# A change to a kernel

A Trainium2 kernel in raw Bass. Each change is traced through the code before it is run; then its result is given, and at the end why.

## The inputs

From the reference program:

~~~python
kernel_name = 'mk_adaln_ffn_d2_seqx_r8_d4e09d'
~~~

The reference program's inputs, by name, type and shape:

~~~text
x: float32 [4, 256, 256]
cond_2048: float32 [4, 256]
L0_cond_W_ih: float32 [256, 768]
L0_cond_W_hh: float32 [256, 768]
L0_cond_b_ih: float32 [768]
L0_cond_b_hh: float32 [768]
L0_ffn_router_w: float32 [256, 8]
L0_ffn_gate_up_w: float32 [8, 256, 256]
L0_ffn_down_w: float32 [8, 128, 256]
L0_ffn_shared_gate_w: float32 [256, 128]
L0_ffn_shared_up_w: float32 [256, 128]
L0_ffn_shared_down_w: float32 [128, 256]
L1_cond_b: float32 [256]
L1_ffn_router_w: float32 [8, 256]
L1_ffn_down_w: float32 [8, 16, 256]
L1_ffn_up_w: float32 [8, 256, 16]
~~~

## The kernel

This version passes the check below.

~~~python
from contextlib import ExitStack
import concourse.bass as bass
from concourse import mybir
F32 = mybir.dt.float32
ALU = mybir.AluOpType
ACT = mybir.ActivationFunctionType
AX = mybir.AxisListType
P = 128
B = 4
D = 256
T = 256
HALVES = D // P
STEPS = P // B
CHUNKS = T // STEPS
G3 = 3 * D
HB = HALVES * B
QUADS = 4
QF = P // QUADS
BLOCK = HALVES * QF
E0, I0 = 8, 128
E1, I1 = 8, 16
UNITS = E0 + 1
TAPS = 4
CARRY = (TAPS - 1) * B
def build(nc, x_c, small_d, bias_d, w_ih_d, w_hh_d, r0_d, gu_d, dn_d, sg_d, su_d, sd_d, r1_d, d1_d, u1_d, out_c):
    with ExitStack() as ctx:
        def sb(name, shape, dt=F32):
            return ctx.enter_context(nc.sbuf_tensor(name, shape, dt))
        def bank(name, shape):
            return ctx.enter_context(nc.psum_tensor(name, shape, F32))
        def sem(name):
            return ctx.enter_context(nc.semaphore(name))
        w_ih = sb("w_ih", [P, HALVES, G3])
        w_hh = sb("w_hh", [P, HALVES, G3])
        gate_up = sb("gate_up", [P, UNITS, HALVES, 2 * I0])
        down = sb("down", [P, UNITS, D])
        router0 = sb("router0", [P, HALVES, E0])
        proj1 = sb("proj1", [P, HALVES, E1 * I1 + E1])
        up1 = sb("up1", [P, D])
        ident = sb("ident", [P, P])
        ones = sb("ones", [P, HALVES, P])
        z_bias_rows = sb("z_bias_rows", [1, 2, D])
        z_bias = sb("z_bias", [1, D])
        r_bias = sb("r_bias", [P, HALVES])
        small = sb("small", [P, HALVES, B + 5])
        cond = small[:, :, 0:B]
        b_in, b_hn, conv_b, b_ir, b_hr = (small[:, :, B + i] for i in range(5))
        table_warm = sb("table_warm", [P, 1])
        before = sb("before", [P, E0, E0])
        hid = [sb(f"hid{i}", [P, 3 * HB + 2]) for i in range(2)]
        turned_r = sb("turned_r", [P, BLOCK])
        r_arg = sb("r_arg", [P, HALVES, B])
        z_rows = sb("z_rows", [P, BLOCK])
        cand_mul = sb("cand_mul", [P, 4 * HB])
        cand_in = sb("cand_in", [P, (STEPS - 1) * 4 * HB + 4 * BLOCK])
        cand_out = sb("cand_out", [P, 4 * HB])
        upd_mul = sb("upd_mul", [P, 3 * BLOCK])
        gi_z = sb("gi_z", [P, D])
        gi_r = sb("gi_r", [P, HALVES, STEPS, B])
        hist = sb("hist", [P, HALVES, P])
        moe0_x = sb("moe0_x", [P, HALVES, P])
        x_pre = sb("x_pre", [P, HALVES, P])
        x_res = sb("x_res", [P, HALVES, P])
        x1 = sb("x1", [P, HALVES, CARRY + P])
        logits0 = sb("logits0", [P, E0])
        sig0 = sb("sig0", [P, E0])
        pairs = sb("pairs", [P, E0, 2, E0])
        rank = sb("rank", [P, E0])
        probs = sb("probs", [P, E0])
        sig_gate = sb("sig_gate", [P, I0])
        act_gate = sb("act_gate", [P, I0])
        hidden0 = [sb(f"hidden0_{i}", [P, I0]) for i in range(2)]
        hidden0_c = [sb(f"hidden0_c_{i}", [P, P]) for i in range(2)]
        y = sb("y", [P, HALVES, P])
        hx1 = sb("hx1", [P, E1 * I1 + E1])
        top1 = sb("top1", [P, 1])
        neg_top1 = sb("neg_top1", [P, 1])
        sig_up = sb("sig_up", [P, E1])
        sig_dn = sb("sig_dn", [P, E1])
        expd = sb("expd", [P, E1])
        total = sb("total", [P, 1])
        chosen = sb("chosen", [P, E1])
        gate1 = sb("gate1", [P, E1])
        sig_hx = sb("sig_hx", [P, E1 * I1])
        act1 = sb("act1", [P, E1 * I1])
        gated1 = sb("gated1", [P, E1 * I1])
        gated1_c = sb("gated1_c", [P, P])
        out_sb = sb("out_sb", [P, HALVES, P])
        ps_r = bank("ps_r", [P, 512])
        ps_hn = bank("ps_hn", [P, 512])
        ps_z = bank("ps_z", [P, 512])
        ps_gi = bank("ps_gi", [P, 512])
        ps_gu = bank("ps_gu", [P, 512])
        ps_t = bank("ps_t", [P, 512])
        ps_moe0 = bank("ps_moe0", [P, 512])
        ps_moe1 = bank("ps_moe1", [P, 512])
        loaded_gru = sem("loaded_gru")
        loaded_in = sem("loaded_in")
        loaded_small = sem("loaded_small")
        loaded_moe = sem("loaded_moe")
        pool_const = sem("pool_const")
        cleared = sem("cleared")
        biases_ready = sem("biases_ready")
        masks_ready = sem("masks_ready")
        x_pre_loaded = sem("x_pre_loaded")
        x_res_loaded = sem("x_res_loaded")
        stored = sem("stored")
        h_ready = sem("h_ready")
        r_summed = sem("r_summed")
        hn_summed = sem("hn_summed")
        z_summed = sem("z_summed")
        r_turned = sem("r_turned")
        r_arg_ready = sem("r_arg_ready")
        z_rows_ready = sem("z_rows_ready")
        cand_parts = sem("cand_parts")
        arg_ready = sem("arg_ready")
        upd_parts = sem("upd_parts")
        hist_kept = sem("hist_kept")
        gi_used = sem("gi_used")
        gi_summed = sem("gi_summed")
        gi_z_ready = sem("gi_z_ready")
        gi_r_ready = sem("gi_r_ready")
        in_summed = sem("in_summed")
        in_ready = sem("in_ready")
        moe0_x_ready = sem("moe0_x_ready")
        logits0_summed = sem("logits0_summed")
        logits0_ready = sem("logits0_ready")
        sig0_ready = sem("sig0_ready")
        rank0_step = sem("rank0_step")
        gu_summed = sem("gu_summed")
        sig_gate_ready = sem("sig_gate_ready")
        act_gate_ready = sem("act_gate_ready")
        hidden0_ready = sem("hidden0_ready")
        hidden0_turned = sem("hidden0_turned")
        hidden0_c_ready = sem("hidden0_c_ready")
        down_summed = sem("down_summed")
        x1_ready = sem("x1_ready")
        conv_step = sem("conv_step")
        proj1_summed = sem("proj1_summed")
        hx1_ready = sem("hx1_ready")
        top1_ready = sem("top1_ready")
        exp_ready = sem("exp_ready")
        rank1_step = sem("rank1_step")
        soft_step = sem("soft_step")
        sig_hx_ready = sem("sig_hx_ready")
        act1_ready = sem("act1_ready")
        gated1_ready = sem("gated1_ready")
        gated1_turned = sem("gated1_turned")
        gated1_c_ready = sem("gated1_c_ready")
        moe1_summed = sem("moe1_summed")
        out_ready = sem("out_ready")
        carried = sem("carried")
        WARM_UPS = 5
        SMALL_LOADS, MOE_LOADS = 2, 9
        CLEARS, BIASES, POOL_CONSTS = 10, 2 + HALVES, 5
        CONV_OPS = HALVES * TAPS
        TAIL_BANKS = 4
        RANK_OPS = 4
        RANK1_OPS = 3
        SOFT_OPS = 6
        def gate_cols(w, k, gate, quad):
            cols = w[:, k, gate * D:(gate + 1) * D] if k is not None else w[:, gate * D:(gate + 1) * D]
            return cols.rearrange("p (c q f) -> p c q f", c=HALVES, q=QUADS)[:, :, quad, :]
        def gate_out(ps, quad):
            return ps[QF * quad:QF * quad + B, 0:BLOCK].rearrange("p (c f) -> p c f", c=HALVES)
        def slot(buf, slots, i):
            return buf.rearrange("p (b c n) -> p c b n", c=HALVES, n=slots)[:, :, :, i]
        def hid_cols(i, k=None):
            h = slot(hid[i % 2][:, 2:2 + 3 * HB], 3, 0)
            return h if k is None else h[:, k, :]
        def turned_slot(buf, slots, i):
            return buf.rearrange("p (f c n) -> p c f n", c=HALVES, n=slots)[:, :, :, i]
        def halves_of(block):
            return block.rearrange("p (c f) -> p c f", c=HALVES)
        def step_slots(i, half):
            steps = cand_in[:, 0:STEPS * 4 * HB].rearrange("p (s b c n) -> p s b c n", s=STEPS, b=B, c=HALVES)
            return steps[:, :, :, half, i]
        def runs_after(n, least):
            return not isinstance(n, int) or n >= least
        FIRST_LOOP, LAST_LOOP = 2, CHUNKS - 2
        def iterations(eng, run):
            run(0, gru=True, pre=True, moe0=False, moe1=False)
            run(1, gru=True, pre=True, moe0=True, moe1=False)
            with eng.Fori(FIRST_LOOP, LAST_LOOP + 1) as c:
                run(c, gru=True, pre=True, moe0=True, moe1=True)
            run(CHUNKS - 1, gru=True, pre=False, moe0=True, moe1=True)
            run(CHUNKS, gru=False, pre=False, moe0=True, moe1=True)
            run(CHUNKS + 1, gru=False, pre=False, moe0=False, moe1=True)
        def turn_at(gru):
            return 3 if gru else 8
        def down_at(gru):
            return 5 if gru else 11
        TAIL_STEPS = 3 * (UNITS - 1) + down_at(False) + 1
        def gu_bank(u, gru):
            return ps_gu if gru else (ps_gu, ps_z, ps_r, ps_hn)[u % TAIL_BANKS]
        def moe1_step(s, moe0, gru):
            return s - 6 if moe0 and not gru else s
        def turned_bank(u, gru):
            return ps_t if gru or u % 2 == 0 else ps_gi
        def rank0_at(gru):
            return 2 if gru else 1
        def unit_of(s, at):
            u, rest = divmod(s - at, 3)
            return u if rest == 0 and 0 <= u < UNITS else None
        block = ctx.enter_context(nc.Block())
        @block.sync
        def _(sp):
            sp.dma_start(small[:, :, :], small_d).then_inc(loaded_small, 16)
            sp.dma_start(z_bias_rows[:, :, :], bias_d).then_inc(loaded_small, 16)
            sp.dma_start(x_pre[:, :, :], x_c[0].rearrange("p (c t) -> p c t", c=HALVES)).then_inc(x_pre_loaded, 16)
            sp.dma_start(w_ih[:, :, :], w_ih_d).then_inc(loaded_in, 16)
            sp.dma_start(w_hh[:, :, :], w_hh_d).then_inc(loaded_gru, 16)
            def run(c, gru, pre, moe0, moe1):
                if pre:
                    sp.wait_ge(in_summed, c + 1)
                    sp.dma_start(x_pre[:, :, :], x_c[c + 1].rearrange("p (c t) -> p c t", c=HALVES))\
                      .then_inc(x_pre_loaded, 16)
                if isinstance(c, int) and c == 0:
                    sp.dma_start(gate_up[:, 1:UNITS, :, :], gu_d).then_inc(loaded_moe, 16)
                    sp.dma_start(down[:, 1:UNITS, :], dn_d).then_inc(loaded_moe, 16)
                    sp.dma_start(router0[:, :, :], r0_d).then_inc(loaded_moe, 16)
                    sp.dma_start(gate_up[:, 0, :, 0:I0], sg_d).then_inc(loaded_moe, 16)
                    sp.dma_start(gate_up[:, 0, :, I0:2 * I0], su_d).then_inc(loaded_moe, 16)
                    sp.dma_start(down[:, 0, :], sd_d).then_inc(loaded_moe, 16)
                    sp.dma_start(proj1[:, :, 0:E1 * I1], d1_d).then_inc(loaded_moe, 16)
                    sp.dma_start(proj1[:, :, E1 * I1:E1 * I1 + E1], r1_d).then_inc(loaded_moe, 16)
                    sp.dma_start(up1[:, :], u1_d).then_inc(loaded_moe, 16)
                if moe0:
                    if runs_after(c, 2):
                        sp.wait_ge(x1_ready, c - 1)
                    sp.dma_start(x_res[:, :, :], x_c[c - 1].rearrange("p (c t) -> p c t", c=HALVES))\
                      .then_inc(x_res_loaded, 16)
                if moe1:
                    sp.wait_ge(out_ready, c - 1)
                    sp.dma_start(out_c[c - 2].rearrange("p (c t) -> p c t", c=HALVES), out_sb[:, :, :])\
                      .then_inc(stored, 16)
            iterations(sp, run)
            sp.wait_ge(stored, 16 * CHUNKS)
        @block.gpsimd
        def _(pool):
            nc.gpsimd.memset(ident[:, :], 0.0).then_inc(pool_const, 1)
            nc.gpsimd.memset(before[:, :, :], 1.0).then_inc(pool_const, 1)
            nc.gpsimd.memset(ones[:, :, :], 1.0).then_inc(pool_const, 1)
            pool.wait_ge(pool_const, 3)
            nc.gpsimd.affine_select(out=ident[:, :], in_=ident[:, :], compare_op=ALU.not_equal, fill=1.0, base=0,
                                    pattern=[[-1, P]], channel_multiplier=1).then_inc(pool_const, 1)
            nc.gpsimd.affine_select(out=before[:, :, :], in_=before[:, :, :], compare_op=ALU.is_gt, fill=0.0, base=0,
                                    pattern=[[1, E0], [-1, E0]], channel_multiplier=0).then_inc(pool_const, 1)
            def run(c, gru, pre, moe0, moe1):
                if not gru:
                    return
                for s in range(STEPS):
                    pool.wait_ge(h_ready, STEPS * c + s + 2)
                    nc.gpsimd.tensor_tensor(hist[:, :, B * s:B * s + B], hid_cols(s + 1), ones[:, :, 0:B], ALU.mult)\
                      .then_inc(hist_kept, 1)
                if isinstance(c, int) and c == CHUNKS - 1:
                    return
                if runs_after(c, 1):
                    pool.wait_ge(gu_summed, UNITS * c)
                pool.wait_ge(hist_kept, STEPS * (c + 1))
                nc.gpsimd.tensor_tensor(moe0_x[:, :, :], hist[:, :, :], ones[:, :, :], ALU.mult)\
                  .then_inc(moe0_x_ready, 1)
                pool.wait_ge(moe0_x_ready, c + 1)
            iterations(pool, run)
        @block.scalar
        def _(act):
            def copy_gi_z(q):
                act.wait_ge(gi_summed, q + 1)
                if runs_after(q, 1):
                    act.wait_ge(gi_used, q)
                nc.scalar.activation(gi_z[:, :], ps_gi[:, 0:D], ACT.Copy).then_inc(gi_z_ready, 1)
            def place_gi_r(q):
                for half in range(HALVES):
                    nc.scalar.activation(
                        gi_r[:, half, :, :],
                        ps_gi[:, D + half * P:D + (half + 1) * P].rearrange("p (s b) -> p s b", b=B),
                        ACT.Identity, bias=r_bias[:, half:half + 1]).then_inc(gi_r_ready, 1)
            def place_in(q):
                act.wait_ge(in_summed, q + 1)
                for half in range(HALVES):
                    nc.scalar.activation(step_slots(2, half),
                                         ps_moe1[:, half * P:(half + 1) * P].rearrange("p (s b) -> p s b", b=B),
                                         ACT.Identity, bias=b_in[:, half:half + 1]).then_inc(in_ready, 1)
            act.wait_ge(biases_ready, BIASES)
            nc.scalar.activation(table_warm[:, :], b_in[:, 0:1], ACT.Sigmoid)
            copy_gi_z(0)
            place_gi_r(0)
            place_in(0)
            def gru_step(c, s):
                n = STEPS * c + s
                act.wait_ge(r_arg_ready, n + 1)
                nc.scalar.activation(slot(cand_mul[:, :], 4, 2), r_arg[:, :, :], ACT.Sigmoid).then_inc(cand_parts, 1)
                act.wait_ge(z_summed, n + 1)
                nc.scalar.activation(z_rows[:, :], ps_z[:, 0:BLOCK], ACT.Sigmoid).then_inc(z_rows_ready, 1)
                act.wait_ge(arg_ready, n + 1)
                four_in = cand_out[:, :].rearrange("p (j four) -> p j four", four=4)[:, :, 2:4]
                trip_out = hid[s % 2][:, 2:2 + 3 * HB].rearrange("p (j three) -> p j three", three=3)[:, :, 1:3]
                nc.scalar.activation(trip_out, four_in, ACT.Tanh, scale=-1.0).then_inc(upd_parts, 1)
            def run(c, gru, pre, moe0, moe1):
                for s in range(STEPS if gru else TAIL_STEPS):
                    if gru:
                        gru_step(c, s)
                    if moe0:
                        q = c - 1
                        if s == rank0_at(gru):
                            act.wait_ge(logits0_ready, q + 1)
                            nc.scalar.activation(sig0[:, :], logits0[:, :], ACT.Sigmoid).then_inc(sig0_ready, 1)
                        u = unit_of(s, 1)
                        if u is not None:
                            n = UNITS * q + u
                            act.wait_ge(gu_summed, n + 1)
                            if u == 0:
                                if runs_after(q, 1):
                                    act.wait_ge(hidden0_ready, n)
                                nc.scalar.activation(sig_gate[:, :], gu_bank(u, gru)[:, 0:I0], ACT.Sigmoid)\
                                  .then_inc(sig_gate_ready, 1)
                            else:
                                act.wait_ge(hidden0_ready, n)
                                if u == 1:
                                    act.wait_ge(rank0_step, RANK_OPS * (q + 1))
                                nc.scalar.activation(sig_gate[:, :], gu_bank(u, gru)[:, 0:I0], ACT.Sigmoid,
                                                     scale=probs[:, u - 1:u]).then_inc(sig_gate_ready, 1)
                        u = unit_of(s, turn_at(gru))
                        if u is not None:
                            n = UNITS * q + u
                            act.wait_ge(hidden0_turned, n + 1)
                            free = n if gru or u == 0 else n - 1
                            if runs_after(free, 1):
                                act.wait_ge(down_summed, free)
                            nc.scalar.activation(hidden0_c[u % 2][:, :], turned_bank(u, gru)[:, 0:P], ACT.Copy)\
                              .then_inc(hidden0_c_ready, 1)
                    if moe1:
                        q = c - 2
                        step = moe1_step(s, moe0, gru)
                        if step == 13:
                            act.wait_ge(top1_ready, 2 * (q + 1))
                            nc.scalar.activation(sig_up[:, :], hx1[:, E1 * I1:E1 * I1 + E1], ACT.Sigmoid,
                                                 bias=neg_top1[:, 0:1]).then_inc(exp_ready, 1)
                            nc.scalar.activation(sig_dn[:, :], hx1[:, E1 * I1:E1 * I1 + E1], ACT.Sigmoid,
                                                 bias=top1[:, 0:1], scale=-1.0).then_inc(exp_ready, 1)
                            nc.scalar.activation(sig_hx[:, :], hx1[:, 0:E1 * I1], ACT.Sigmoid).then_inc(sig_hx_ready, 1)
                        if step == 19:
                            act.wait_ge(gated1_turned, q + 1)
                            nc.scalar.activation(gated1_c[:, :], ps_moe1[:, D:D + P], ACT.Copy).then_inc(gated1_c_ready, 1)
                    if pre:
                        if s == STEPS - 2:
                            copy_gi_z(c + 1)
                        if s == STEPS - 1:
                            place_gi_r(c + 1)
                            place_in(c + 1)
            iterations(act, run)
        @block.vector
        def _(dve):
            for part in (ps_r[:, 0:BLOCK], ps_hn[:, 0:BLOCK], ps_z[:, 0:BLOCK], cand_mul[:, :], upd_mul[:, 0:3 * HB], hid[0][:, :], hid[1][:, :], x1[:, :, 0:CARRY]):
                nc.vector.memset(part, 0.0).then_inc(cleared, 1)
            for half in range(HALVES):
                nc.vector.memset(step_slots(3, half), 0.0).then_inc(cleared, 1)
            dve.wait_ge(loaded_small, 16 * SMALL_LOADS)
            nc.vector.tensor_tensor(z_bias[:, :], z_bias_rows[:, 0, :], z_bias_rows[:, 1, :], ALU.add)\
              .then_inc(biases_ready, 1)
            nc.vector.tensor_tensor(r_bias[:, :], b_ir, b_hr, ALU.add).then_inc(biases_ready, 1)
            dve.wait_ge(cleared, CLEARS)
            nc.vector.memset(slot(cand_mul[:, :], 4, 1), 1.0).then_inc(masks_ready, 1)
            nc.vector.memset(slot(cand_mul[:, :], 4, 3), -1.0).then_inc(masks_ready, 1)
            nc.vector.memset(slot(upd_mul[:, 0:3 * HB], 3, 1), 1.0).then_inc(masks_ready, 1)
            nc.vector.tensor_copy(hid_cols(0), cond).then_inc(h_ready, 1)
            for half in range(HALVES):
                nc.vector.tensor_copy(step_slots(0, half), b_hn[:, half:half + 1, None].to_broadcast([P, STEPS, B]))\
                  .then_inc(biases_ready, 1)
            dve.wait_ge(biases_ready, BIASES)
            dve.wait_ge(masks_ready, 3)
            dve.wait_ge(pool_const, POOL_CONSTS)
            def turn_rh(c, n, s):
                dve.wait_ge(r_summed, n + 1)
                nc.vector.transpose(turned_r[:, :], ps_r[:, 0:BLOCK]).then_inc(r_turned, 1)
                if s == 0:
                    dve.wait_ge(gi_r_ready, HALVES * (c + 1))
                dve.wait_ge(r_turned, n + 1)
                nc.vector.tensor_tensor(r_arg[:, :, :], halves_of(turned_r[:, :])[:, :, 0:B], gi_r[:, :, s, :], ALU.add)\
                  .then_inc(r_arg_ready, 1)
                dve.wait_ge(hn_summed, n + 1)
                nc.vector.transpose(turned_slot(cand_in[:, 4 * HB * s:4 * HB * s + 4 * BLOCK], 4, 1),
                                    halves_of(ps_hn[:, 0:BLOCK])).then_inc(cand_parts, 1)
            def candidate(c, n, s):
                dve.wait_ge(cand_parts, 2 * (n + 1))
                if s == 0:
                    dve.wait_ge(in_ready, HALVES * (c + 1))
                nc.vector.tensor_tensor_scan(cand_out[:, :], cand_mul[:, :], cand_in[:, 4 * HB * s:4 * HB * (s + 1)],
                                             0.0, ALU.mult, ALU.add).then_inc(arg_ready, 1)
            def turn_z(n):
                dve.wait_ge(z_rows_ready, n + 1)
                nc.vector.transpose(turned_slot(upd_mul[:, :], 3, 2), halves_of(z_rows[:, :])).then_inc(upd_parts, 1)
            def update(n, s):
                dve.wait_ge(upd_parts, 2 * (n + 1))
                if runs_after(n, 2):
                    dve.wait_ge(hist_kept, n - 1)
                nc.vector.tensor_tensor_scan(hid[(s + 1) % 2][:, 0:3 * HB], upd_mul[:, 0:3 * HB],
                                             hid[s % 2][:, 2:2 + 3 * HB], 0.0, ALU.mult, ALU.add).then_inc(h_ready, 1)
            def compare(values, which, op):
                at_j = values[:, None, :].to_broadcast([P, E0, E0])
                at_e = values[:, :, None].to_broadcast([P, E0, E0])
                return nc.vector.tensor_tensor(pairs[:, :, which, :], at_j, at_e, op)
            def unit_hidden(q, u, gru):
                n = UNITS * q + u
                ps_unit = gu_bank(u, gru)
                dve.wait_ge(sig_gate_ready, n + 1)
                if u == 0:
                    nc.vector.tensor_tensor(act_gate[:, :], ps_unit[:, 0:I0], sig_gate[:, :], ALU.mult)\
                      .then_inc(act_gate_ready, 1)
                else:
                    nc.vector.scalar_tensor_tensor(act_gate[:, :], ps_unit[:, 0:I0], probs[:, u - 1:u], sig_gate[:, :],
                                                   ALU.mult, ALU.mult).then_inc(act_gate_ready, 1)
                dve.wait_ge(act_gate_ready, n + 1)
                turned_units = n if gru or u == 0 else n - 1
                if runs_after(turned_units, 1):
                    dve.wait_ge(hidden0_turned, turned_units)
                if u == 0:
                    nc.vector.tensor_tensor(hidden0[u % 2][:, :], ps_unit[:, I0:2 * I0], act_gate[:, :], ALU.mult)\
                      .then_inc(hidden0_ready, 1)
                else:
                    nc.vector.scalar_tensor_tensor(hidden0[u % 2][:, :], ps_unit[:, I0:2 * I0], probs[:, u - 1:u],
                                                   act_gate[:, :], ALU.mult, ALU.mult).then_inc(hidden0_ready, 1)
            def moe0_part(q, s, gru):
                if s == rank0_at(gru):
                    dve.wait_ge(logits0_summed, q + 1)
                    nc.vector.tensor_copy(logits0[:, :], ps_t[:, 0:E0]).then_inc(logits0_ready, 1)
                if s == rank0_at(gru) + 1:
                    dve.wait_ge(logits0_ready, q + 1)
                    compare(logits0, 0, ALU.is_gt)
                    compare(logits0, 1, ALU.is_equal).then_inc(rank0_step, 1)
                    dve.wait_ge(rank0_step, RANK_OPS * q + 1)
                    nc.vector.tensor_tensor(pairs[:, :, 1, :], pairs[:, :, 1, :], before[:, :, :], ALU.mult)\
                      .then_inc(rank0_step, 1)
                if s == rank0_at(gru) + 2:
                    dve.wait_ge(rank0_step, RANK_OPS * q + 2)
                    nc.vector.tensor_reduce(rank[:, :], pairs[:, :, :, :], AX.XY, ALU.add).then_inc(rank0_step, 1)
                    dve.wait_ge(rank0_step, RANK_OPS * q + 3)
                    dve.wait_ge(sig0_ready, q + 1)
                    nc.vector.scalar_tensor_tensor(probs[:, :], rank[:, :], 1.5, sig0[:, :], ALU.is_lt, ALU.mult)\
                      .then_inc(rank0_step, 1)
                u = unit_of(s, 2)
                if u is not None:
                    unit_hidden(q, u, gru)
                if s == (STEPS - 2 if gru else TAIL_STEPS - 1):
                    dve.wait_ge(down_summed, UNITS * (q + 1))
                    dve.wait_ge(x_res_loaded, 16 * (q + 1))
                    if runs_after(q, 1):
                        dve.wait_ge(carried, q)
                    nc.vector.tensor_tensor(x1[:, :, CARRY:CARRY + P],
                                            ps_moe0[:, 0:D].rearrange("p (c t) -> p c t", c=HALVES), x_res[:, :, :],
                                            ALU.add).then_inc(x1_ready, 1)
            def conv(q, tap):
                for half in range(HALVES):
                    src = x1[:, half, B * tap:B * tap + P]
                    w = cond[:, half, tap:tap + 1]
                    if tap == 0:
                        if runs_after(q, 1):
                            dve.wait_ge(proj1_summed, q)
                        nc.vector.tensor_scalar(y[:, half, :], src, w, conv_b[:, half:half + 1], ALU.mult, ALU.add)\
                          .then_inc(conv_step, 1)
                    else:
                        dve.wait_ge(conv_step, CONV_OPS * q + HALVES * (tap - 1) + half + 1)
                        nc.vector.scalar_tensor_tensor(y[:, half, :], src, w, y[:, half, :], ALU.mult, ALU.add)\
                          .then_inc(conv_step, 1)
            def moe1_part(q, s):
                if s == 0:
                    dve.wait_ge(x1_ready, q + 1)
                if s in (0, 1, 6, 7):
                    conv(q, (0, 1, 6, 7).index(s))
                logits = hx1[:, E1 * I1:E1 * I1 + E1]
                if s == 12:
                    dve.wait_ge(proj1_summed, q + 1)
                    nc.vector.tensor_copy(hx1[:, :], ps_moe1[:, 0:E1 * I1 + E1]).then_inc(hx1_ready, 1)
                    dve.wait_ge(hx1_ready, q + 1)
                    nc.vector.tensor_reduce(top1[:, :], logits, AX.X, ALU.max).then_inc(top1_ready, 1)
                    compare(logits, 0, ALU.is_gt)
                    dve.wait_ge(top1_ready, 2 * q + 1)
                    nc.vector.tensor_scalar(neg_top1[:, :], top1[:, :], -1.0, None, ALU.mult).then_inc(top1_ready, 1)
                if s == 13:
                    compare(logits, 1, ALU.is_equal).then_inc(rank1_step, 1)
                    dve.wait_ge(rank1_step, RANK1_OPS * q + 1)
                    nc.vector.tensor_tensor(pairs[:, :, 1, :], pairs[:, :, 1, :], before[:, :, :], ALU.mult)\
                      .then_inc(rank1_step, 1)
                if s == 15:
                    dve.wait_ge(exp_ready, 2 * (q + 1))
                    nc.vector.reciprocal(sig_dn[:, :], sig_dn[:, :]).then_inc(soft_step, 1)
                    dve.wait_ge(rank1_step, RANK1_OPS * q + 2)
                    nc.vector.tensor_reduce(rank[:, :], pairs[:, :, :, :], AX.XY, ALU.add).then_inc(rank1_step, 1)
                    dve.wait_ge(soft_step, SOFT_OPS * q + 1)
                    nc.vector.tensor_tensor(expd[:, :], sig_up[:, :], sig_dn[:, :], ALU.mult).then_inc(soft_step, 1)
                    dve.wait_ge(soft_step, SOFT_OPS * q + 2)
                    nc.vector.tensor_reduce(total[:, :], expd[:, :], AX.X, ALU.add).then_inc(soft_step, 1)
                if s == 16:
                    dve.wait_ge(rank1_step, RANK1_OPS * (q + 1))
                    nc.vector.scalar_tensor_tensor(chosen[:, :], rank[:, :], 1.5, expd[:, :], ALU.is_lt, ALU.mult)\
                      .then_inc(soft_step, 1)
                    dve.wait_ge(soft_step, SOFT_OPS * q + 3)
                    nc.vector.reciprocal(total[:, :], total[:, :]).then_inc(soft_step, 1)
                    dve.wait_ge(sig_hx_ready, q + 1)
                    nc.vector.tensor_tensor(act1[:, :], hx1[:, 0:E1 * I1], sig_hx[:, :], ALU.mult)\
                      .then_inc(act1_ready, 1)
                    dve.wait_ge(soft_step, SOFT_OPS * q + 5)
                    nc.vector.tensor_scalar(gate1[:, :], chosen[:, :], total[:, 0:1], None, ALU.mult)\
                      .then_inc(soft_step, 1)
                if s == 18:
                    dve.wait_ge(act1_ready, q + 1)
                    dve.wait_ge(soft_step, SOFT_OPS * (q + 1))
                    nc.vector.tensor_tensor(gated1[:, :].rearrange("p (e i) -> p e i", e=E1),
                                            act1[:, :].rearrange("p (e i) -> p e i", e=E1),
                                            gate1[:, :, None].to_broadcast([P, E1, I1]), ALU.mult)\
                      .then_inc(gated1_ready, 1)
                if s == 24:
                    dve.wait_ge(moe1_summed, q + 1)
                    if runs_after(q, 1):
                        dve.wait_ge(stored, 16 * q)
                    nc.vector.tensor_tensor(out_sb[:, :, :], ps_moe1[:, 0:D].rearrange("p (c t) -> p c t", c=HALVES),
                                            x1[:, :, CARRY:CARRY + P], ALU.add).then_inc(out_ready, 1)
                if s == 25:
                    nc.vector.tensor_copy(x1[:, :, 0:CARRY], x1[:, :, P:P + CARRY]).then_inc(carried, 1)
            def run(c, gru, pre, moe0, moe1):
                for s in range(STEPS if gru else TAIL_STEPS):
                    if gru:
                        n = STEPS * c + s
                        turn_rh(c, n, s)
                        candidate(c, n, s)
                        turn_z(n)
                        update(n, s)
                    if moe0:
                        moe0_part(c - 1, s, gru)
                    if moe1:
                        moe1_part(c - 2, moe1_step(s, moe0, gru))
            iterations(dve, run)
        @block.tensor
        def _(pe):
            def input_z(q, s):
                n = STEPS * q + s
                if s == 0:
                    pe.wait_ge(gi_z_ready, q + 1)
                if runs_after(n, 1):
                    pe.wait_ge(z_rows_ready, n)
                for quad in range(QUADS):
                    last = nc.tensor.matmul(gate_out(ps_z, quad), ident[:, B * s:B * s + B],
                                            gate_cols(gi_z, None, 0, quad), start=True, stop=False,
                                            skip_group_check=True)
                if s == STEPS - 1:
                    last.then_inc(gi_used, 1)
            def gru_step(c, s):
                n = STEPS * c + s
                pe.wait_ge(h_ready, n + 1)
                for ps, gate, summed in ((ps_r, 0, r_summed), (ps_hn, 2, hn_summed), (ps_z, 1, z_summed)):
                    for k in range(HALVES):
                        for quad in range(QUADS):
                            last = nc.tensor.matmul(gate_out(ps, quad), hid_cols(s, k), gate_cols(w_hh, k, gate, quad),
                                                    start=(gate != 1 and k == 0), stop=(k == HALVES - 1),
                                                    skip_group_check=True)
                    last.then_inc(summed, 1)
            COLS = D // P
            PRE_PARTS = COLS + HALVES * COLS + HALVES * HALVES
            def pre_rz(q, j):
                if j == 0:
                    if runs_after(q, 1):
                        pe.wait_ge(gi_z_ready, q)
                        pe.wait_ge(gi_r_ready, HALVES * q)
                if j == COLS:
                    pe.wait_ge(x_pre_loaded, 16 * (q + 1))
                k, col = j // COLS - 1, j % COLS
                if k < 0:
                    nc.tensor.matmul(ps_gi[:, P * col:P * (col + 1)], ones[0:1, 0, :], z_bias[0:1, P * col:P * (col + 1)],
                                     start=(col == 0), stop=False, skip_group_check=True)
                elif k < HALVES:
                    nc.tensor.matmul(ps_gi[:, P * col:P * (col + 1)], x_pre[:, k, :],
                                     w_ih[:, k, D + P * col:D + P * (col + 1)], start=False, stop=(k == HALVES - 1),
                                     skip_group_check=True)
                else:
                    half, k = divmod(j - COLS - HALVES * COLS, HALVES)
                    last = nc.tensor.matmul(ps_gi[:, D + half * P:D + (half + 1) * P],
                                            w_ih[:, k, half * P:(half + 1) * P], x_pre[:, k, :], start=False,
                                            stop=(k == HALVES - 1), skip_group_check=True)
                if j == PRE_PARTS - 1:
                    last.then_inc(gi_summed, 1)
            def pre_in(q, j, moe1_done):
                half, k = j // HALVES, j % HALVES
                if j == 0:
                    if runs_after(q, 1):
                        pe.wait_ge(in_ready, HALVES * q)
                    if moe1_done is not None:
                        pe.wait_ge(out_ready, moe1_done)
                last = nc.tensor.matmul(ps_moe1[:, half * P:(half + 1) * P],
                                        w_ih[:, k, 2 * D + half * P:2 * D + (half + 1) * P], x_pre[:, k, :],
                                        start=(j == 0), stop=(k == HALVES - 1), skip_group_check=True)
                if j == 2 * HALVES - 1:
                    last.then_inc(in_summed, 1)
            def moe0_logits(q, x):
                if runs_after(q, 1):
                    pe.wait_ge(hidden0_c_ready, UNITS * q)
                for k in range(HALVES):
                    last = nc.tensor.matmul(ps_t[:, 0:E0], x[:, k, :], router0[:, k, :], start=(k == 0),
                                            stop=(k == HALVES - 1))
                last.then_inc(logits0_summed, 1)
            def moe0_part(q, s, gru):
                x = moe0_x if gru else hist
                if s == 0 and gru:
                    pe.wait_ge(moe0_x_ready, q + 1)
                elif s == 0:
                    pe.wait_ge(hist_kept, T)
                    moe0_logits(q, x)
                u = unit_of(s, 0)
                if u is not None:
                    n = UNITS * q + u - (0 if gru else TAIL_BANKS - 1)
                    if runs_after(n, 1):
                        pe.wait_ge(hidden0_ready, n)
                    nc.tensor.matmul(gu_bank(u, gru)[:, 0:2 * I0], x[:, 0, :], gate_up[:, u, 0, :], start=True,
                                     stop=False)
                u = unit_of(s, 1)
                if u is not None:
                    last = nc.tensor.matmul(gu_bank(u, gru)[:, 0:2 * I0], x[:, 1, :], gate_up[:, u, 1, :],
                                            start=False, stop=True)
                    last.then_inc(gu_summed, 1)
                if s == 2 and gru:
                    moe0_logits(q, x)
                u = unit_of(s, turn_at(gru))
                if u is not None:
                    n = UNITS * q + u
                    pe.wait_ge(hidden0_ready, n + 1)
                    if u == 0:
                        pe.wait_ge(logits0_ready, q + 1)
                    else:
                        pe.wait_ge(hidden0_c_ready, n if gru else n - 1)
                    nc.tensor.transpose(turned_bank(u, gru)[:, 0:P], hidden0[u % 2][:, :], ident[:, :]).then_inc(hidden0_turned, 1)
                u = unit_of(s, down_at(gru))
                if u is not None:
                    n = UNITS * q + u
                    pe.wait_ge(hidden0_c_ready, n + 1)
                    if u == 0 and runs_after(q, 1):
                        pe.wait_ge(x1_ready, q)
                    for half in range(HALVES):
                        last = nc.tensor.matmul(ps_moe0[:, half * P:(half + 1) * P],
                                                down[:, u, half * P:(half + 1) * P], hidden0_c[u % 2][:, :],
                                                start=(u == 0 and half == 0), stop=(u == UNITS - 1),
                                                skip_group_check=True)
                    last.then_inc(down_summed, 1)
            def moe1_part(q, s):
                if s in (8, 10):
                    k = (8, 10).index(s)
                    if k == 0:
                        pe.wait_ge(conv_step, CONV_OPS * (q + 1))
                        placed = min(q + 3, CHUNKS) if isinstance(q, int) else q + 3
                        pe.wait_ge(in_ready, HALVES * placed)
                        if runs_after(q, 1):
                            pe.wait_ge(out_ready, q)
                    last = nc.tensor.matmul(ps_moe1[:, 0:E1 * I1 + E1], y[:, k, :], proj1[:, k, :], start=(k == 0),
                                            stop=(k == HALVES - 1))
                    if k == HALVES - 1:
                        last.then_inc(proj1_summed, 1)
                if s == 19:
                    pe.wait_ge(gated1_ready, q + 1)
                    pe.wait_ge(hx1_ready, q + 1)
                    nc.tensor.transpose(ps_moe1[:, D:D + P], gated1[:, :], ident[:, :]).then_inc(gated1_turned, 1)
                if s in (20, 22):
                    half = (20, 22).index(s)
                    if half == 0:
                        pe.wait_ge(gated1_c_ready, q + 1)
                    last = nc.tensor.matmul(ps_moe1[:, half * P:(half + 1) * P], up1[:, half * P:(half + 1) * P],
                                            gated1_c[:, :], start=(half == 0), stop=True, skip_group_check=True)
                    if half == HALVES - 1:
                        last.then_inc(moe1_summed, 1)
            RZ_AT = (1, 2, 4, 5, 7, 11, 13, 14, 16, 17)
            IN_AT = (27, 27, 28, 28)
            def pre_part(q, s, moe1_done):
                for j, at in enumerate(RZ_AT):
                    if at == s:
                        pre_rz(q, j)
                for j, at in enumerate(IN_AT):
                    if at == s:
                        pre_in(q, j, moe1_done)
            LONE_WARM_UPS = {7: 6, 18: 7}
            def keep_warm(blocks=2, bank=ps_gu):
                nc.tensor.matmul(bank[:, 0:P * blocks], ident[:, :], ones[:, 0:blocks, :], start=True, stop=True)
            def run(c, gru, pre, moe0, moe1):
                if isinstance(c, int) and c == 1:
                    pe.wait_ge(loaded_moe, 16 * MOE_LOADS)
                for s in range(STEPS if gru else TAIL_STEPS):
                    if gru:
                        gru_step(c, s)
                    if moe0:
                        moe0_part(c - 1, s, gru)
                    if moe1:
                        moe1_part(c - 2, moe1_step(s, moe0, gru))
                    if pre:
                        pre_part(c + 1, s, c - 1 if moe1 else None)
                    if gru and (moe0 or s not in IN_AT) and (s >= STEPS - 2 or not moe0):
                        keep_warm()
                    elif gru and not pre and (s in RZ_AT or s in IN_AT):
                        pe.wait_ge(gi_r_ready, HALVES * CHUNKS)
                        keep_warm(1, ps_gi)
                    if not moe0 and not gru and s in LONE_WARM_UPS:
                        for _ in range(LONE_WARM_UPS[s]):
                            keep_warm()
                    if gru and s < STEPS - 1:
                        input_z(c, s + 1)
                    elif pre:
                        input_z(c + 1, 0)
            pe.wait_ge(pool_const, POOL_CONSTS)
            for _ in range(WARM_UPS):
                keep_warm()
            pe.wait_ge(biases_ready, BIASES)
            pe.wait_ge(cleared, CLEARS)
            for j in range(COLS):
                pre_rz(0, j)
            pe.wait_ge(loaded_in, 16)
            for j in range(COLS, PRE_PARTS):
                pre_rz(0, j)
            for j in range(2 * HALVES):
                pre_in(0, j, None)
            input_z(0, 0)
            pe.wait_ge(loaded_gru, 16)
            iterations(pe, run)
def kernel(x, cond_2048, L0_cond_W_ih, L0_cond_W_hh, L0_cond_b_ih, L0_cond_b_hh, L0_ffn_router_w, L0_ffn_gate_up_w,
           L0_ffn_down_w, L0_ffn_shared_gate_w, L0_ffn_shared_up_w, L0_ffn_shared_down_w, L1_cond_b, L1_ffn_router_w,
           L1_ffn_down_w, L1_ffn_up_w):
    import numpy as np
    import concourse.bacc as bacc
    from concourse.bass_utils import run_bass_kernel_spmd
    def halves(w):
        w = np.asarray(w)
        return w.reshape((HALVES, P) + w.shape[1:]).swapaxes(0, 1)
    chunked = np.asarray(x).reshape(B, CHUNKS, STEPS, HALVES, P).transpose(1, 4, 3, 2, 0)
    arrays = {
        "x_c": chunked.reshape(CHUNKS, P, D),
        "small": np.concatenate([halves(np.asarray(cond_2048).T)] + [
            halves(np.asarray(v))[:, :, None]
            for v in (L0_cond_b_ih[2 * D:], L0_cond_b_hh[2 * D:], L1_cond_b, L0_cond_b_ih[:D], L0_cond_b_hh[:D])], axis=2),
        "bias": np.stack([np.asarray(L0_cond_b_ih)[D:2 * D], np.asarray(L0_cond_b_hh)[D:2 * D]])[None],
        "w_ih": halves(L0_cond_W_ih),
        "w_hh": halves(L0_cond_W_hh),
        "r0": halves(L0_ffn_router_w),
        "gu": np.asarray(L0_ffn_gate_up_w).reshape(E0, HALVES, P, 2 * I0).transpose(2, 0, 1, 3),
        "dn": np.asarray(L0_ffn_down_w).transpose(1, 0, 2),
        "sg": halves(L0_ffn_shared_gate_w),
        "su": halves(L0_ffn_shared_up_w),
        "sd": np.asarray(L0_ffn_shared_down_w),
        "r1": halves(np.asarray(L1_ffn_router_w).T),
        "d1": halves(np.asarray(L1_ffn_down_w).transpose(2, 0, 1).reshape(D, E1 * I1)),
        "u1": np.asarray(L1_ffn_up_w).transpose(0, 2, 1).reshape(E1 * I1, D),
    }
    arrays = {f"in_{name}": np.ascontiguousarray(a) for name, a in arrays.items()}
    nc = bacc.Bacc("TRN2", target_bir_lowering=False, num_devices=1)
    args = [nc.dram_tensor(name, a.shape, mybir.dt.from_np(a.dtype), kind="ExternalInput").ap()
            for name, a in arrays.items()]
    out = nc.dram_tensor("out_c", (CHUNKS, P, D), F32, kind="ExternalOutput").ap()
    build(nc, *args, out)
    got = run_bass_kernel_spmd(nc, [arrays], core_ids=[0]).results[0]["out_c"]
    return got.reshape(CHUNKS, P, HALVES, STEPS, B).transpose(4, 0, 3, 2, 1).reshape(B, T, D)
~~~

## The check

Each version is built for the chip and then run in the instruction-level simulator with its race detector on. The run must end, and the outputs must be finite and agree with the reference within bounds. A version can fail by a data race, a semaphore race, a deadlock, NaN or inf, wrong values, a read of memory that it has not written, or a refusal by the build. The simulator fills memory that was never written with NaN and refuses most reads of bytes that still belong to an earlier tile.

## Change 1, to the kernel above

~~~diff
--- before.py
+++ after.py
@@ -67,8 +67,8 @@
         pairs = sb("pairs", [P, E0, 2, E0])
         rank = sb("rank", [P, E0])
         probs = sb("probs", [P, E0])
-        sig_gate = sb("sig_gate", [P, I0])
-        act_gate = sb("act_gate", [P, I0])
+        sig_gate = [sb(f"sig_gate{i}", [P, I0]) for i in range(2)]
+        act_gate = [sb(f"act_gate{i}", [P, I0]) for i in range(2)]
         hidden0 = [sb(f"hidden0_{i}", [P, I0]) for i in range(2)]
         hidden0_c = [sb(f"hidden0_c_{i}", [P, P]) for i in range(2)]
         y = sb("y", [P, HALVES, P])
@@ -187,9 +187,9 @@
             run(CHUNKS, gru=False, pre=False, moe0=True, moe1=True)
             run(CHUNKS + 1, gru=False, pre=False, moe0=False, moe1=True)
         def turn_at(gru):
-            return 3 if gru else 8
+            return 3 if gru else 5
         def down_at(gru):
-            return 5 if gru else 11
+            return 5 if gru else 8
         TAIL_STEPS = 3 * (UNITS - 1) + down_at(False) + 1
         def gu_bank(u, gru):
             return ps_gu if gru else (ps_gu, ps_z, ps_r, ps_hn)[u % TAIL_BANKS]
@@ -309,16 +309,16 @@
                         if u is not None:
                             n = UNITS * q + u
                             act.wait_ge(gu_summed, n + 1)
+                            left = n if gru or u == 0 else n - 1
+                            if runs_after(left, 1):
+                                act.wait_ge(hidden0_ready, left)
                             if u == 0:
-                                if runs_after(q, 1):
-                                    act.wait_ge(hidden0_ready, n)
-                                nc.scalar.activation(sig_gate[:, :], gu_bank(u, gru)[:, 0:I0], ACT.Sigmoid)\
+                                nc.scalar.activation(sig_gate[u % 2][:, :], gu_bank(u, gru)[:, 0:I0], ACT.Sigmoid)\
                                   .then_inc(sig_gate_ready, 1)
                             else:
-                                act.wait_ge(hidden0_ready, n)
                                 if u == 1:
                                     act.wait_ge(rank0_step, RANK_OPS * (q + 1))
-                                nc.scalar.activation(sig_gate[:, :], gu_bank(u, gru)[:, 0:I0], ACT.Sigmoid,
+                                nc.scalar.activation(sig_gate[u % 2][:, :], gu_bank(u, gru)[:, 0:I0], ACT.Sigmoid,
                                                      scale=probs[:, u - 1:u]).then_inc(sig_gate_ready, 1)
                         u = unit_of(s, turn_at(gru))
                         if u is not None:
@@ -405,21 +405,21 @@
                 ps_unit = gu_bank(u, gru)
                 dve.wait_ge(sig_gate_ready, n + 1)
                 if u == 0:
-                    nc.vector.tensor_tensor(act_gate[:, :], ps_unit[:, 0:I0], sig_gate[:, :], ALU.mult)\
+                    nc.vector.tensor_tensor(act_gate[u % 2][:, :], ps_unit[:, 0:I0], sig_gate[u % 2][:, :], ALU.mult)\
                       .then_inc(act_gate_ready, 1)
                 else:
-                    nc.vector.scalar_tensor_tensor(act_gate[:, :], ps_unit[:, 0:I0], probs[:, u - 1:u], sig_gate[:, :],
+                    nc.vector.scalar_tensor_tensor(act_gate[u % 2][:, :], ps_unit[:, 0:I0], probs[:, u - 1:u], sig_gate[u % 2][:, :],
                                                    ALU.mult, ALU.mult).then_inc(act_gate_ready, 1)
                 dve.wait_ge(act_gate_ready, n + 1)
                 turned_units = n if gru or u == 0 else n - 1
                 if runs_after(turned_units, 1):
                     dve.wait_ge(hidden0_turned, turned_units)
                 if u == 0:
-                    nc.vector.tensor_tensor(hidden0[u % 2][:, :], ps_unit[:, I0:2 * I0], act_gate[:, :], ALU.mult)\
+                    nc.vector.tensor_tensor(hidden0[u % 2][:, :], ps_unit[:, I0:2 * I0], act_gate[u % 2][:, :], ALU.mult)\
                       .then_inc(hidden0_ready, 1)
                 else:
                     nc.vector.scalar_tensor_tensor(hidden0[u % 2][:, :], ps_unit[:, I0:2 * I0], probs[:, u - 1:u],
-                                                   act_gate[:, :], ALU.mult, ALU.mult).then_inc(hidden0_ready, 1)
+                                                   act_gate[u % 2][:, :], ALU.mult, ALU.mult).then_inc(hidden0_ready, 1)
             def moe0_part(q, s, gru):
                 if s == rank0_at(gru):
                     dve.wait_ge(logits0_summed, q + 1)
~~~

### Trace

1. The diff, hunk by hunk.
   - Buffers: `sig_gate` and `act_gate` each become lists of two `[P, I0]` SBUF tensors.
   - Schedule: in the tail (`gru=False`), `turn_at` goes from 8 to 5 and `down_at` from 11 to 8. `TAIL_STEPS`, derived from `down_at(False)`, changes too.
   - ScalarE: the wait on `hidden0_ready` becomes `left = n if gru or u == 0 else n - 1`, and the sigmoid writes `sig_gate[u % 2]`.
   - VectorE: `unit_hidden` reads `sig_gate[u % 2]`, and writes and reads `act_gate[u % 2]`.

2. Space and names. Two more tensors of 128 fp32 add 1 KiB per partition. The largest residents are `gate_up` at 9·2·256·4 = 18432 bytes, `down` at 9216 and the two GRU weights at 6144 each, so the sum is far below the roughly 208 KiB usable. Every use of both names is in the changed lines, and all carry `[u % 2]`. Each buffer is written by the sigmoid or the first multiply of a unit before that unit reads it. All operands start at partition 0.

3. Tail length. `TAIL_STEPS` was 24+11+1 = 36 and is now 24+8+1 = 33, so s runs 0..32.
   - Does moe1 still fit? In `run(CHUNKS)`, `moe1_step` gives s-6, so its last step, 25, falls on s=31. In `run(CHUNKS + 1)` it falls on s=25. Both fit.
   - Unit 8 turns at s=29 and its down product is at s=32, the last step. The x1 add fires at `TAIL_STEPS - 1` = 32. No unit is cut off.

4. Is the x1 add at s=32 still behind the previous chunk's reads of x1? It waits `down_summed >= UNITS*(q+1)` and `carried >= q`. With q = CHUNKS-1 = 7, the seventh `carried` comes from moe1 step 25 of chunk 6, at s=31 on the same queue. It is therefore issued before the wait, with no self-deadlock. The output add reading x1 is at s=30, ahead of the copy on VectorE's strict FIFO. The margin is one step, and it suffices.

5. `sig_gate` reuse. In the loop, `left = n`, the same value as before. For q=0, u=0, `runs_after(0, 1)` skips the wait, as `runs_after(q, 1)` did; for every later unit n is at least 1 or an expression. In the tail with q=7:
   - u=0, n=63: waits 63. Unit 8 of chunk 6 used slot 0 and is finished.
   - u=1, n=64: waits 63. Slot 1 was last used by unit 7 of chunk 6, finished. The `rank0_step` wait remains.
   - u=2, n=65: waits 64. Slot 0 was last read by unit 0, whose `hidden0_ready` makes the count 64.
   - u=8, n=71: waits 70, so unit 6, the last user of slot 0, is finished.

   The odd `UNITS` makes unit 8 and the next unit 0 share slot 0, but unit 0 always waits the full n. Each overwrite therefore follows its reader's completion.

6. `act_gate` reuse. The write for unit u waits `sig_gate_ready >= n+1`. That sigmoid itself waited for `hidden0_ready >= n-1`, so the final multiply of unit u-2, reader of the same slot, has completed. The read of `act_gate[u % 2]` follows `act_gate_ready >= n+1`, which closes the same-engine read-after-write that the Trainium skill's VectorE page warns is not safe by queue order alone.

7. `hidden0` and `hidden0_c` under the earlier turn.
   - `hidden0[u % 2]` is rewritten after `hidden0_turned >= n-1`, so unit u-2 is transposed. The transpose waits `hidden0_ready >= n+1`.
   - `hidden0_c[u % 2]` is rewritten after `down_summed >= n-1`, so unit u-2 has been consumed. For u=0 the wait is n. The down product waits `hidden0_c_ready >= n+1`.

   These counts do not depend on the step distances, so moving the steps weakens none of them.

8. PSUM banks. Could the sigmoid of unit u collide with another engine now that it may run beside unit u-1's multiplies?
   - Tail banks rotate over `ps_gu, ps_z, ps_r, ps_hn`, so units u and u-1 use different banks. The Trainium skill's PSUM page says different banks run clean while a shared bank and quadrant collides, even read against read.
   - The product for u+4 into the same bank waits `hidden0_ready >= UNITS*q + u + 1`, that is, unit u finished, its sigmoid included.
   - The VectorE reads of unit u follow its sigmoid through `sig_gate_ready`.
   - Transposes alternate `ps_t` and `ps_gi`. Unit u waits `hidden0_c_ready >= n-1`, so the copy of u-2 out of that bank is done. Unit 0 also waits `logits0_ready`, covering the logits in `ps_t`. Unit 1's first use of `ps_gi` comes after `gi_r_ready >= HALVES * CHUNKS`, waited in the last GRU run.
   - `ps_moe0` is read only after all nine units' down products.

9. Can the engines now wait in a ring? The tail queues by step:
   - TensorE at 3u+5: turn u, then down u-1. Turn u needs hidden u (VectorE at 3u+2) and copy u-2 (ScalarE at 3u-1). Down u-1 needs copy u-1 (ScalarE at 3u+2).
   - ScalarE at 3u+5: copy u needs turn u (TensorE, same step, ahead of that step's down) and down u-2 (TensorE at 3u+2).
   - ScalarE at 3u+1: sigmoid u needs the gate product (TensorE, same step) and hidden u-2 (VectorE at 3u-4).
   - VectorE at 3u+2: needs sigmoid u (ScalarE at 3u+1) and turn u-2 (TensorE at 3u-1).

   First trip: hidden 0 at s=2, turn 0 and copy 0 at s=5, down 0 at s=8. Middle, u=4: hidden at 14, turn and copy at 17, down at 20. Last, u=8: 26, 29, 32. Each wait points to an earlier step, or to the same step in the order TensorE, ScalarE, VectorE, so no cycle forms.

10. Crossing with moe1 in the tail. TensorE at s=14 needs VectorE's conv at s=13. VectorE at s=18 needs the TensorE projection at 16. ScalarE at 19 needs VectorE at 18. TensorE at 25 needs VectorE at 24, and at 26 needs ScalarE at 25. VectorE at 30 needs TensorE at 28. The inserted turn on TensorE at s=14 is unit 3, needing VectorE at 11; at s=26 it is unit 7, needing VectorE at 23. Shared `pairs` and `rank` are used by moe0 at s=2..3 and moe1 at s=18..22, both on VectorE, in the unchanged order.

11. Last run. `keep_warm` at s=7 and 18 of `run(CHUNKS + 1)` writes `ps_gu`, which unit 8 used. TensorE already waited for unit 8's `hidden0_ready` at its turn, s=29, so the readers are done. No semaphore gained a second incrementing engine; each moved wait still counts completions of one in-order producer.

12. Weighing. The riskiest new access is ScalarE's write to `sig_gate[u % 2]` while unit u-1 may still be in VectorE. It is closed by `act.wait_ge(hidden0_ready, left)` with `left = n - 1`, exactly two slots deep, with the full wait at u=0 for the odd wrap. The tightest schedule point is carry at s=31 before the x1 add at s=32, and it holds. The forecast is a pass.

Verdict before the run: it passes the check (chance of passing: 95 in 100).

### Result

The version passed the check.

## Why change 1 passed

A near version failed with a data race:

~~~text
RaceCondition: Single-core race (core 0)
WRITE(act_gate) without proper synchronization with prior op READ(act_gate) which is DVE instruction #1895, but this WRITE is only synchronized with DVE instructions through #1894.
[cut]
~~~

From that version to this one:

~~~diff
--- before.py
+++ after.py
@@ -69,5 +69,5 @@
         probs = sb("probs", [P, E0])
         sig_gate = [sb(f"sig_gate{i}", [P, I0]) for i in range(2)]
-        act_gate = sb("act_gate", [P, I0])
+        act_gate = [sb(f"act_gate{i}", [P, I0]) for i in range(2)]
         hidden0 = [sb(f"hidden0_{i}", [P, I0]) for i in range(2)]
         hidden0_c = [sb(f"hidden0_c_{i}", [P, P]) for i in range(2)]
@@ -406,8 +406,8 @@
                 dve.wait_ge(sig_gate_ready, n + 1)
                 if u == 0:
-                    nc.vector.tensor_tensor(act_gate[:, :], ps_unit[:, 0:I0], sig_gate[u % 2][:, :], ALU.mult)\
+                    nc.vector.tensor_tensor(act_gate[u % 2][:, :], ps_unit[:, 0:I0], sig_gate[u % 2][:, :], ALU.mult)\
                       .then_inc(act_gate_ready, 1)
                 else:
-                    nc.vector.scalar_tensor_tensor(act_gate[:, :], ps_unit[:, 0:I0], probs[:, u - 1:u], sig_gate[u % 2][:, :],
+                    nc.vector.scalar_tensor_tensor(act_gate[u % 2][:, :], ps_unit[:, 0:I0], probs[:, u - 1:u], sig_gate[u % 2][:, :],
                                                    ALU.mult, ALU.mult).then_inc(act_gate_ready, 1)
                 dve.wait_ge(act_gate_ready, n + 1)
@@ -416,9 +416,9 @@
                     dve.wait_ge(hidden0_turned, turned_units)
                 if u == 0:
-                    nc.vector.tensor_tensor(hidden0[u % 2][:, :], ps_unit[:, I0:2 * I0], act_gate[:, :], ALU.mult)\
+                    nc.vector.tensor_tensor(hidden0[u % 2][:, :], ps_unit[:, I0:2 * I0], act_gate[u % 2][:, :], ALU.mult)\
                       .then_inc(hidden0_ready, 1)
                 else:
                     nc.vector.scalar_tensor_tensor(hidden0[u % 2][:, :], ps_unit[:, I0:2 * I0], probs[:, u - 1:u],
-                                                   act_gate[:, :], ALU.mult, ALU.mult).then_inc(hidden0_ready, 1)
+                                                   act_gate[u % 2][:, :], ALU.mult, ALU.mult).then_inc(hidden0_ready, 1)
             def moe0_part(q, s, gru):
                 if s == rank0_at(gru):
~~~

The place most exposed is `act_gate`. In the tail, ScalarE now waits only `hidden0_ready >= n - 1` (`left = n if gru or u == 0 else n - 1`), so the sigmoid of unit u, and with it `sig_gate_ready`, no longer shows that unit u-1's final multiply has ended. VectorE's first multiply waits only `sig_gate_ready >= n + 1` before writing `act_gate`.

`act_gate[u % 2]` keeps this right: the slot's last reader is unit u-2, whose `hidden0_ready` brings the count to n-1, exactly what the sigmoid waited for. At u=0 the wait is the full n, which covers the odd `UNITS`, where unit 8 and the next unit 0 share slot 0.

The near version had one `act_gate` and the same two `sig_gate` tensors. Its message names the WRITE of `act_gate` against the prior READ, DVE #1895, with order shown only through #1894. That read is likely the preceding unit's `hidden0` multiply, and #1894 likely the write it waited for with `act_gate_ready`. The rule comes from the message, and the Trainium skill's VectorE page likewise warns that queue order alone does not make a same-engine read-after-write safe. The kernel before the change was protected by `act.wait_ge(hidden0_ready, n)`.

On a chip. No chip run of this version is shown, and a pass in the simulator leaves that open.

The trace in hindsight. The forecast was right. Step 6 decided it: it ties the `act_gate` write to the reader two units back through `hidden0_ready >= n-1`, and the near version's message names that buffer.

Step 9 is false in one claim: "Each wait points to an earlier step, or to the same step in the order TensorE, ScalarE, VectorE". In the tail `rank0_at` is 1, so ScalarE's `sig0` at s=1 waits `logits0_ready`, which VectorE raises at s=1. No cycle follows, since that copy needs only TensorE's logits from s=0. Step 8 is inexact where it says unit 0 "also" waits `logits0_ready`: at its turn unit 0 takes that wait in place of the `hidden0_c_ready` wait, and the earlier copies are covered by the `hidden0_c_ready` wait in `moe0_logits` at s=0.

Step 12 ranks `sig_gate` as riskiest; the near run failed at `act_gate`. The result settles the deadlock and carry questions for the simulator only.

To carry over. When a wait on a later stage is relaxed by one unit to let an earlier buffer run two deep, check every other buffer on that chain, including one written and read by a single engine, for order it drew from the stronger wait.
